# Rebalancing of PE-selected and Pool-gathered edge tiles in the first and last turns, a shift of the early MLP schedule, and a reordering of start-up loads, stray-edge reductions and base loads

A Trainium2 kernel in raw Bass, reviewed for correctness before it was run.

## The reference

~~~python
import numpy as np
import jax
import jax.numpy as jnp
def _softmax(x, axis=-1):
    return jax.nn.softmax(x, axis=axis)
def _gelu(x):
    return jax.nn.gelu(x, approximate=True)
def _silu(x):
    return jax.nn.silu(x)
def _sigmoid(x):
    return jax.nn.sigmoid(x)
def _layernorm(x, axis=-1, eps=1e-05):
    m = jnp.mean(x, axis=axis, keepdims=True)
    v = jnp.var(x, axis=axis, keepdims=True)
    return (x - m) / jnp.sqrt(v + eps)
def _scatter_add(tgt, idx, src, axis=0):
    return tgt.at[idx].add(src)
def _segment_sum(src, seg, n):
    return jax.ops.segment_sum(src, seg, n)
kernel_name = 'mk_gnn_preln_d1_gnn_r8_fca230'
def setup_inputs(seed: int=0):
    np.random.seed(seed)
    _w = jnp.asarray
    def _rec_inputs():
        import jax
        import jax.numpy as jnp
        _gk = jax.random.key(seed)
        x = -0.000202 + 1 * jax.random.normal(jax.random.fold_in(_gk, 1), (6250, 64), jnp.float32)
        _s = jax.random.randint(jax.random.fold_in(_gk, 2), (100000,), 0, 6250, jnp.int32)
        _d = jax.random.randint(jax.random.fold_in(_gk, 3), (100000,), 0, 6250, jnp.int32)
        _loop = jnp.arange(6250, dtype=jnp.int32)
        src = jnp.concatenate([_s, _d, _loop])
        dst = jnp.concatenate([_d, _s, _loop])
        _o = jnp.argsort(dst, stable=True)
        src = src[_o]
        dst = dst[_o]
        edge_attr_64 = -5.16925e-05 + 1.00005 * jax.random.normal(jax.random.fold_in(_gk, 11), (206250, 64), jnp.float32)
        return (x, src, dst, edge_attr_64)
    x, src, dst, edge_attr_64 = _rec_inputs()
    def _L0_gnn_setup():
        import jax, jax.numpy as jnp
        import numpy as np
        N_NODES = 12500
        N_EDGES = 200000
        D = 64
        key = jax.random.key(seed)
        ks = jax.random.split(key, 7)
        x = jax.random.normal(ks[0], (N_NODES, D), dtype=jnp.float32)
        edge_index = jax.random.randint(ks[1], (2, N_EDGES), 0, N_NODES, dtype=jnp.int64)
        edge_attr = jax.random.normal(ks[2], (N_EDGES, D), dtype=jnp.float32)
        s = 1.0 / np.sqrt(D)
        W1 = jax.random.normal(ks[3], (D, D), dtype=jnp.float32) * s
        b1 = jnp.zeros((D,), dtype=jnp.float32)
        W2 = jax.random.normal(ks[4], (D, D), dtype=jnp.float32) * s
        b2 = jnp.zeros((D,), dtype=jnp.float32)
        return {'x': x, 'edge_index': edge_index, 'edge_attr': edge_attr, 'W1': W1, 'b1': b1, 'W2': W2, 'b2': b2}
    _L0_gnn_all = _L0_gnn_setup()
    _L0_gnn_in = {k: v for k, v in _L0_gnn_all.items() if k in ('W1', 'b1', 'W2', 'b2')}
    del _L0_gnn_all
    return {'x': x, 'src': src, 'dst': dst, 'edge_attr_64': edge_attr_64, 'L0_gnn_W1': _L0_gnn_in['W1'], 'L0_gnn_b1': _L0_gnn_in['b1'], 'L0_gnn_W2': _L0_gnn_in['W2'], 'L0_gnn_b2': _L0_gnn_in['b2']}
def reference(x, src, dst, edge_attr_64, L0_gnn_W1, L0_gnn_b1, L0_gnn_W2, L0_gnn_b2):
    import jax
    import jax.numpy as jnp
    def _L0_gnn_ref(x, edge_index, edge_attr, W1, b1, W2, b2):
        import jax, jax.numpy as jnp
        import numpy as np
        N_NODES = 12500
        N_EDGES = 200000
        D = 64
        src = edge_index[0]
        dst = edge_index[1]
        msg = jax.nn.relu(x[src] + edge_attr)
        agg = jax.ops.segment_sum(msg, dst, num_segments=x.shape[0])
        h = x + agg
        h = jax.nn.relu(h @ W1 + b1)
        return h @ W2 + b2
    edge_index = jnp.stack([src, dst])
    h = jnp.maximum(_layernorm(x, axis=-1), 0.0)
    x = x + _L0_gnn_ref(h, edge_index, edge_attr_64, L0_gnn_W1, L0_gnn_b1, L0_gnn_W2, L0_gnn_b2)
    return x
_drawn_inputs = setup_inputs
def setup_inputs(seed=0):
    import zlib
    import numpy as np
    out = dict(_drawn_inputs(seed))
    spreads = {'L0_gnn_b1': (0.0, 0.8), 'L0_gnn_b2': (0.0, 0.8)}
    factors = {}
    for name, (base, spread) in spreads.items():
        noise = np.random.default_rng([zlib.crc32(name.encode()), seed]).standard_normal(out[name].shape)
        drawn = base * np.exp(spread * noise) if base else spread * noise
        out[name] = jnp.asarray(drawn.astype(out[name].dtype))
    for name, factor in factors.items():
        out[name] = (out[name] * factor).astype(out[name].dtype)
    return out
~~~

## The kernel before

This version passed the check below.

Parts that the change does not touch are left out, as marked.

~~~python
from contextlib import ExitStack
import numpy as np
import concourse.bass as bass
from concourse import mybir
from concourse.alu_op_type import AluOpType as ALU
ACT = mybir.ActivationFunctionType
F32 = mybir.dt.float32
I32 = mybir.dt.int32
AX_X = mybir.AxisListType.X
P = 128
D = 64
EPS = 1e-5
N_NODES = 6250
N_EDGES = 206250
NODES_PER_PART = -(-N_NODES // P)
NODES_PAD = NODES_PER_PART * P
GROUP = 7
N_GROUPS = NODES_PER_PART // GROUP
assert N_GROUPS * GROUP == NODES_PER_PART
TILES_PER_CHUNK = 13
CHUNK = TILES_PER_CHUNK * P
N_CHUNKS = -(-N_EDGES // CHUNK)
EDGES_PAD = N_CHUNKS * CHUNK
SLOTS = 4
TURNS = N_CHUNKS // SLOTS
assert TURNS * SLOTS == N_CHUNKS
STEP = round(P * N_NODES / N_EDGES)
MARGIN = 2 * STEP
SPAN = 5 * STEP
WIN = (TILES_PER_CHUNK - 1) * STEP + SPAN
AGG_COLS = MARGIN + NODES_PAD + WIN
BLOCK = 64
N_BLOCKS = NODES_PAD // BLOCK
BANK = 512
TURN_ROWS = (4, GROUP - 4)
FIRST_HALF = 4
POOL_CENTRES = (1, 3, 5)
STEP_COLS = GROUP * P // 2
EARLY_GROUPS = N_GROUPS - 1
EARLY_NODES = EARLY_GROUPS * GROUP * P
LAST_ROWS = 3
PARTS = [range(g * GROUP, (g + 1) * GROUP) for g in range(EARLY_GROUPS)] + \
    [range(EARLY_GROUPS * GROUP, NODES_PER_PART - LAST_ROWS), range(NODES_PER_PART - LAST_ROWS, NODES_PER_PART)]
PENULT = EARLY_GROUPS
LAST = PENULT + 1
LAST_NODES = PARTS[LAST][0] * P
LAST_CHUNK = -(-LAST_NODES * N_EDGES // (N_NODES * CHUNK)) + 4
STEPS = [(part, start, start + STEP_COLS) for part in range(EARLY_GROUPS) for start in (0, STEP_COLS)] + \
    [(part, 0, len(PARTS[part]) * P) for part in (PENULT, LAST)]
EARLY_CHUNK = -(-EARLY_NODES * N_EDGES // (N_NODES * CHUNK)) + 4
EARLY_TURNS = range(28, TURNS)
assert SLOTS * EARLY_TURNS[0] <= EARLY_CHUNK + 2
PE_TILES = (3, 4, 3, 4)
PE_FIRST = (2, 2, 3, 4)
PE_LAST = ((3, 3, 3, 3), (3, 2, 3, 2), (3, 2, 3, 3))
PE_MAX = max(PE_TILES)
PE_TURN = sum(PE_TILES)
assert PE_FIRST[-1] == PE_TILES[-1] and PE_MAX == max(*PE_FIRST, *PE_LAST[0], *PE_LAST[1], *PE_LAST[2])
CAND = GROUP
KEY_BLOCKS = N_GROUPS
CAND_BANKS = 4
F16 = mybir.dt.float16
BF16 = mybir.dt.bfloat16
SCALE = 2048.0
assert D ** 0.5 * SCALE < 65504
ROUND = 1.5 * 2.0 ** 23
def pe_tiles(t, u):
    if isinstance(t, int):
        return PE_FIRST[u] if t == 0 else PE_LAST[t - EARLY_TURNS[0]][u] if t in EARLY_TURNS else PE_TILES[u]
    return PE_TILES[u]
def pool_tiles(t, u):
    return TILES_PER_CHUNK - pe_tiles(t, u)
def pe_before(t, u, i=0):
    if isinstance(t, int):
        return sum(pe_tiles(c // SLOTS, c % SLOTS) for c in range(t * SLOTS + u)) + i
    return t * PE_TURN + (sum(PE_FIRST) - PE_TURN + sum(PE_TILES[:u]) + i)
def pool_through(t, u):
    if isinstance(t, int):
        return sum(pool_tiles(k, u) for k in range(t + 1))
    return t * pool_tiles(1, u) + pool_tiles(0, u)
def cand_bank(t, u, i):
    if isinstance(t, int) and t == 0:
        return (sum(PE_FIRST[:u]) + i + PE_TURN - sum(PE_FIRST)) % CAND_BANKS
    if isinstance(t, int) and t in EARLY_TURNS:
        return (pe_before(t, u, i) - pe_before(EARLY_TURNS[0], 0)) % CAND_BANKS
    return (sum(PE_TILES[:u]) + i) % CAND_BANKS
def bank_uses_before(t, u, i):
    if isinstance(t, int):
        used = [pe_before(k // SLOTS, k % SLOTS, j) + 1 for k in range(t * SLOTS + u + 1)
                for j in range(pe_tiles(k // SLOTS, k % SLOTS))
                if (k < t * SLOTS + u or j < i) and cand_bank(k // SLOTS, k % SLOTS, j) == cand_bank(t, u, i)]
        return used[-1] if used else None
    place = sum(PE_TILES[:u]) + i
    same = [q for q in range(place) if q % CAND_BANKS == place % CAND_BANKS]
    if same:
        return pe_before(t, 0, same[-1] + 1)
    return pe_before(t, 0, [q for q in range(PE_TURN) if q % CAND_BANKS == place % CAND_BANKS][-1] + 1 - PE_TURN)
EARLY_AT = EARLY_CHUNK + 4
assert EARLY_AT + EARLY_GROUPS < N_CHUNKS and N_CHUNKS - SLOTS < LAST_CHUNK < N_CHUNKS
def early_first(c):
    return c - EARLY_AT if 0 <= c - EARLY_AT < EARLY_GROUPS else None
PENULT_STEP, LAST_STEP = len(STEPS) - 2, len(STEPS) - 1
def steps_through(part):
    return sum(p <= part for p, _, _ in STEPS)
def early_second(c):
    return early_first(c - 1)
def build(nc, x_rows, x_cols, src_t, src_keys, src_cands, dst_t, base_t, edges_t, w1, b1, w2, b2, out):
    h_table = nc.dram_tensor("h_table", [NODES_PAD, D], F32, kind="Internal").ap()
    h_store = h_table.rearrange("(a p b) d -> p a (b d)", a=N_GROUPS, p=P)
    key_table = nc.dram_tensor("key_table", [P, P * PE_MAX], F16, kind="Internal").ap()
    with ExitStack() as ctx:
        def sb(name, shape, dt=F32):
            return ctx.enter_context(nc.sbuf_tensor(name, shape, dt))
        def sem(name):
            return ctx.enter_context(nc.semaphore(name))
        xh = sb("xh", [P, 2 * NODES_PER_PART, D])
        x_a = xh[:, 0:NODES_PER_PART, :]
        h_a = xh[:, NODES_PER_PART:, :]
        edge_sum, rest = [x_a.rearrange("p j d -> p (j d)")[:, i * TILES_PER_CHUNK * D:(i + 1) * TILES_PER_CHUNK * D]
                          .rearrange("p (r d) -> p r d", d=D) for i in range(2)]
        z1 = h_a[0:D + 1].rearrange("p j d -> p (j d)")[:, 0:4 * STEP_COLS].rearrange("p (k n) -> p k n", k=2)
# ... lines 122 to 145 left out
        rel_0 = sb("rel_0", [P, N_CHUNKS, TILES_PER_CHUNK], I32)
        rel = sb("rel", [P, N_CHUNKS, TILES_PER_CHUNK], I32)
        rel_max = sb("rel_max", [P, 1])
        rel_min = sb("rel_min", [P, 1])
        low = sb("low", [P, 1])
        outside = sb("outside", [P, 1])
# ... lines 152 to 157 left out
        onehot = [sb(f"onehot{u}", [P, TILES_PER_CHUNK, WIN], BF16) for u in range(SLOTS)]
        src_k = sb("src_k", [P, P * PE_MAX], I32)
        key_h = sb("key_h", [P, P * PE_MAX], F16)
        src_c = sb("src_c", [P, N_CHUNKS, PE_MAX], I32)
# ... lines 162 to 184 left out
        ps = [ctx.enter_context(nc.psum_tensor(f"ps{i}", [P, BANK], F32)) for i in range(4)]
        ps_cand = [ctx.enter_context(nc.psum_tensor(f"ps_cand{i}", [P, BANK], F32)) for i in range(CAND_BANKS)]
        x_loaded = [sem(f"x_loaded{g}") for g in range(N_GROUPS)]
        meta_loaded = sem("meta_loaded")
        keys_loaded = sem("keys_loaded")
        dve_sums = sem("dve_sums")
        agg_zeroed = sem("agg_zeroed")
# ... lines 192 to 274 left out
        def first(t):
            return isinstance(t, int) and t == 0
        def back(t, u, n):
            return (t, u - n) if u >= n else (t - 1, u - n + SLOTS)
# ... lines 279 to 293 left out
        def rest_of_top(u):
            return nc.vector.scalar_tensor_tensor(out=rest, in0=edge_sum, scalar=0.0, in1=msg[u][:, :, 0, :],
                                                  op0=ALU.max, op1=ALU.subtract)
        def middle_part(u):
            return nc.scalar.activation(msg[u][:, :, 1, :], rest, ACT.Copy)
# ... lines 299 to 316 left out
            nc.scalar.activation(z1[0:D, part % 2, start:stop], bank[0:D, 0:stop - start], ACT.Relu,
                                 bias=b1_sb[:, 0:1]).then_inc(ready, 1)
        def second_layer(part, bank, ready, done, last_read):
            nc.tensor.wait_ge(ready, steps_through(part))
            if last_read is not None:
                nc.tensor.wait_ge(*last_read)
            for i in range(len(PARTS[part])):
                last = nc.tensor.matmul(bank[:, i * D:(i + 1) * D], z1[:, part % 2, i * P:(i + 1) * P],
                                        w2_sb[:, :], start=True, stop=True)
            last.then_inc(done, 1)
        def part_rows(part):
            return slice(PARTS[part][0], PARTS[part][-1] + 1)
        def add_residual(part, bank, done, ready):
            nc.vector.wait_ge(done, part + 1)
            nc.vector.tensor_tensor(out_sb[:, part_rows(part), :], x_b[:, part_rows(part), :],
                                    bank[:, 0:len(PARTS[part]) * D].rearrange("p (j d) -> p j d", d=D),
                                    ALU.add).then_inc(ready, 1)
        def store_out(part, ready, stored):
            nc.sync.wait_ge(ready, part + 1)
            nc.sync.dma_start(out[:, part_rows(part), :], out_sb[:, part_rows(part), :]).then_inc(stored, 16)
        block = ctx.enter_context(nc.Block())
        @block.sync
        def _(sp):
            for g in range(0, N_GROUPS, 2):
                sp.dma_start(x_a[:, group_rows(g), :], x_rows[:, g, :, :]).then_inc(x_loaded[g], 16)
            for u in range(SLOTS):
                sp.dma_start(idx[u][:, :], src_t[u]).then_inc(idx_loaded[u], 16)
            sp.wait_ge(keys_made, 1)
            sp.dma_start(key_table, key_h[:, :]).then_inc(keys_stored, 16)
            sp.wait_ge(keys_stored, 16)
            for u in range(SLOTS):
                sp.dma_start(key[u][:, :], key_table[u].partition_broadcast(P)).then_inc(key_loaded[u], 16)
            for g in range(N_GROUPS):
                sp.wait_ge(h_ready, g + 1)
                sp.dma_start(h_store[:, g, :], h_a[:, group_rows(g), :].rearrange("p b d -> p (b d)")
                             ).then_inc(h_stored, 16)
            for u in range(SLOTS):
                sp.dma_start(edge[u][:, :, :], edges_t[u]).then_inc(edge_loaded[u], 16)
            sp.dma_start(b1_sb[:, :], b1).then_inc(weights_loaded, 16)
            for half in range(2):
                sp.dma_start(w1_sb[half * D:(half + 1) * D, :], w1).then_inc(weights_loaded, 16)
            sp.dma_start(w2_sb[0:D, :], w2).then_inc(weights_loaded, 16)
            sp.dma_start(w2_sb[D:D + 1, :], b2).then_inc(weights_loaded, 16)
            sp.dma_start(x_b[:, :, :], x_cols).then_inc(weights_loaded, 16)
            def load_chunk(t, u):
                row = bass.ds(t * SLOTS + u, 1)
                sp.wait_ge(keyhot_ready, t * SLOTS + (u + 1 - SLOTS))
# ... lines 364 to 369 left out
                sp.dma_start(edge[u][:, :, :], edges_t[row].rearrange("c p r d -> (c p) r d")
                             ).then_inc(edge_loaded[u], 16)
            with sp.Fori(1, EARLY_TURNS[0]) as t:
                for u in range(SLOTS):
                    load_chunk(t, u)
            for t in EARLY_TURNS:
                for u in range(SLOTS):
                    load_chunk(t, u)
# ... lines 378 to 392 left out
        def _(pool):
# ... lines 394 to 408 left out
            pool.wait_ge(place_step, 1)
            nc.gpsimd.tensor_tensor(rel[:, :, :], rel_0[:, :, :],
                                    tile_start[:, :].unsqueeze(1).to_broadcast([P, N_CHUNKS, TILES_PER_CHUNK]),
                                    ALU.subtract).then_inc(places_made, 1)
            pool.wait_ge(h_stored, 16 * N_GROUPS)
            for u in range(SLOTS):
                pool.wait_ge(idx_loaded[u], 16)
                gather_rows(u, pool_tiles(0, u), gathered[u])
            def gather_chunk(t, u):
                pool.wait_ge(idx_loaded[u], t * 16 + 16)
                pool.wait_ge(summed, t * SLOTS + (u + 1 - SLOTS))
                pool.sem_inc(slot_taken, 1)
                gather_rows(u, pool_tiles(t, u), gathered[u])
            with pool.Fori(1, EARLY_TURNS[0]) as t:
                for u in range(SLOTS):
                    gather_chunk(t, u)
            for t in EARLY_TURNS:
                for u in range(SLOTS):
                    gather_chunk(t, u)
            pool.wait_ge(flag_ready, 1)
            flag = pool.value_load(outside_i[0:1, 0:1], min_val=0, max_val=P)
            with pool.If(flag > 0):
                with pool.Fori(0, N_CHUNKS) as c:
                    pool.wait_ge(g_free, c + 1)
                    pool.wait_ge(g_idx_loaded, c * 16 + 16)
                    pool.sem_inc(slot_taken, 1)
                    gather_rows(0, TILES_PER_CHUNK, g_gathered)
        @block.scalar
        def _(act):
            act.dma_start(src_k[:, :], src_keys).then_inc(keys_loaded, 16)
            for g in range(1, N_GROUPS, 2):
                act.dma_start(x_a[:, group_rows(g), :], x_rows[:, g, :, :]).then_inc(x_loaded[g], 16)
            act.dma_start(src_c[:, :, :], src_cands).then_inc(meta_loaded, 16)
            act.dma_start(dst_i[:, :, :], dst_t).then_inc(meta_loaded, 16)
            act.dma_start(base_i[:, :], base_t.partition_broadcast(P)).then_inc(meta_loaded, 16)
            act.wait_ge(consts_made, 1)
            nc.scalar.activation(root_seen[:, :], eps_col[:, :], ACT.Sqrt)
            for g in range(N_GROUPS):
                if g in POOL_CENTRES:
                    act.wait_ge(centred_by_pool, POOL_CENTRES.index(g) + 1)
                else:
                    act.wait_ge(centred, g + 1 - sum(k < g for k in POOL_CENTRES))
                nc.scalar.activation(x_sq[:, group_rows(g), :], x_a[:, group_rows(g), :], ACT.Square
                                     ).then_inc(squared, 1)
            for groups in (range(FIRST_HALF), range(FIRST_HALF, N_GROUPS)):
                j = slice(groups[0] * GROUP, (groups[-1] + 1) * GROUP)
                act.wait_ge(summed_sq, groups[-1] + 1)
                nc.scalar.activation(row_std[:, j], row_ssq[:, j], ACT.Sqrt, bias=eps_col[:, 0:1],
                                     scale=1.0 / D).then_inc(std_ready, 1)
            agg_rows = agg[0:D, MARGIN:MARGIN + NODES_PAD].rearrange("d (a p b) -> d a b p", a=N_GROUPS, b=GROUP)
            for g in range(N_GROUPS):
                act.wait_ge(h_ready, g + 1)
                nc.scalar.activation(table_hi[:, g, :, :], h_a[:, group_rows(g), :].rearrange("p b d -> p d b"),
                                     ACT.Copy, scale=SCALE).then_inc(table_hi_made, 1)
                for bank, n in enumerate(TURN_ROWS):
                    b = sum(TURN_ROWS[:bank])
                    act.wait_ge(turned, g * len(TURN_ROWS) + bank + 1)
                    nc.scalar.activation(agg_rows[:, g, b:b + n, :],
                                         ps[bank][0:D, 0:n * P].rearrange("d (b p) -> d b p", p=P),
                                         ACT.Copy).then_inc(turned_copied, 1)
            def round_chunk(t, u, between=None):
                act.wait_ge(summed, t * SLOTS + (u + 1))
                top_part(u).then_inc(top_ready, 1)
                if between is not None:
                    for k in (2 * between, 2 * between + 1):
                        first_relu(k, ps[2 + k % 2], layer1_done, z1_ready)
                act.wait_ge(rest_ready, t * SLOTS + (u + 1))
                middle_part(u).then_inc(middle_ready, 1)
            with act.Fori(0, EARLY_TURNS[0]) as t:
                for u in range(SLOTS):
                    round_chunk(t, u)
            act.wait_ge(table_made, N_GROUPS)
            act.wait_ge(masks_made, 1)
            nc.scalar.activation(z1[D:D + 1, :, :].rearrange("p k n -> p (k n)"),
                                 cand_mask[D:D + 1, :, :].rearrange("p t b -> p (t b)")[:, 0:4 * STEP_COLS],
                                 ACT.Copy, scale=0.0, bias=1.0).then_inc(ones_made, 1)
            act.wait_ge(weights_loaded, 16 * 6)
            for t in EARLY_TURNS:
                for u in range(SLOTS):
                    round_chunk(t, u, early_first(t * SLOTS + u + 1))
            first_relu(PENULT_STEP, ps[2], layer1_done, z1_ready)
            act.wait_ge(flag_ready, 1)
            flag = act.value_load(outside_i[0:1, 0:1], min_val=0, max_val=P)
            with act.If(flag > 0):
                with act.Fori(0, N_CHUNKS) as c:
                    act.wait_ge(g_summed, c + 1)
                    top_part(0).then_inc(g_top, 1)
                    act.wait_ge(g_rest, c + 1)
                    middle_part(0).then_inc(g_middle, 1)
                for k in range(LAST_STEP):
# ... lines 499 to 501 left out
        def _(dve):
            steps = [0]
            def then(ins):
                steps[0] += 1
                ins.then_inc(dve_step, 1)
# ... lines 507 to 513 left out
            nc.vector.tensor_copy(iota_pf[:, :], iota_p[:, :])
            then(nc.vector.tensor_copy(iota_f[:, :], iota_i[:, :]))
            nc.vector.tensor_scalar(ident[:, :], iota_f[:, :], iota_pf[:, 0:1], None,
                                    ALU.is_equal).then_inc(ident_made, 1)
            def quotient(out, steps_of, n):
                then(nc.vector.tensor_scalar(steps_of[0], n, 1.0 / CAND, -(CAND // 2) / CAND, ALU.mult, ALU.add))
                then(nc.vector.tensor_scalar(steps_of[1], steps_of[0], ROUND, None, ALU.add))
                return nc.vector.tensor_scalar(out, steps_of[1], -ROUND, None, ALU.add)
            dve.wait_ge(keys_loaded, 16)
            quotient(key_h[:, :], quot_k, src_k[:, :]).then_inc(keys_made, 1)
            def compare_keys(t, u):
                n = pe_tiles(t, u) * P
# ... lines 526 to 532 left out
            def means(g):
# ... lines 534 to 536 left out
                if g not in POOL_CENTRES:
                    dve.wait_ge(mean_ready, g + 1)
                    centre(nc.vector, g).then_inc(centred, 1)
            for g in range(N_GROUPS):
                dve.wait_ge(x_loaded[g], 16)
                nc.vector.tensor_reduce(row_sum[:, group_rows(g)], x_a[:, group_rows(g), :], AX_X,
                                        ALU.add).then_inc(dve_sums, 1)
                if g >= 1:
                    means(g - 1)
            means(N_GROUPS - 1)
            for g in range(N_GROUPS):
                dve.wait_ge(squared, g + 1)
                nc.vector.tensor_reduce(row_ssq[:, group_rows(g)], x_sq[:, group_rows(g), :], AX_X,
                                        ALU.add).then_inc(summed_sq, 1)
            for half, groups in enumerate((range(FIRST_HALF), range(FIRST_HALF, N_GROUPS))):
                j = slice(groups[0] * GROUP, (groups[-1] + 1) * GROUP)
                dve.wait_ge(std_ready, half + 1)
                then(nc.vector.reciprocal(row_rstd[:, j], row_std[:, j]))
                for g in groups:
                    dve.wait_ge(squared, g + 1)
                    nc.vector.scalar_tensor_tensor(
                        out=h_a[:, group_rows(g), :], in0=x_a[:, group_rows(g), :], scalar=0.0,
                        in1=row_rstd[:, group_rows(g)].unsqueeze(2).to_broadcast([P, GROUP, D]),
                        op0=ALU.max, op1=ALU.mult).then_inc(h_ready, 1)
            compare_keys(0, 0)
            for g in range(N_GROUPS):
                dve.wait_ge(table_hi_made, g + 1)
                nc.vector.scalar_tensor_tensor(out=table_lo[:, g, :, :],
                                               in0=h_a[:, group_rows(g), :].rearrange("p b d -> p d b"), scalar=SCALE,
                                               in1=table_hi[:, g, :, :], op0=ALU.mult, op1=ALU.subtract
                                               ).then_inc(table_made, 1)
            def candidate_masks(chunks):
                tiles = slice(chunks.start * PE_MAX, chunks.stop * PE_MAX)
                n = tiles.stop - tiles.start
                return nc.vector.tensor_tensor(cand_mask[:, tiles, :],
                                               cand[:, chunks, :].rearrange("p c r -> p (c r)").unsqueeze(2)
                                               .to_broadcast([P, n, CAND]),
                                               iota_f[:, 0:CAND].unsqueeze(1).to_broadcast([P, n, CAND]),
                                               ALU.is_equal)
            def candidate_numbers():
                then(nc.vector.tensor_copy(src_cf[:, :, :], src_c[:, :, :]))
                then(quotient(quot_c0[:, :, :], (quot_c0[:, :, :], quot_c1[:, :, :]), src_cf[:, :, :]))
                then(nc.vector.scalar_tensor_tensor(out=cand[:, :, :], in0=quot_c0[:, :, :], scalar=-float(CAND),
                                                    in1=src_cf[:, :, :], op0=ALU.mult, op1=ALU.add))
            def outside_edges():
                then(nc.vector.tensor_reduce(rel_max[:, :], rel[:, :, :], mybir.AxisListType.XY, ALU.max))
                then(nc.vector.tensor_reduce(rel_min[:, :], rel[:, :, :], mybir.AxisListType.XY, ALU.min))
                then(nc.vector.tensor_copy(base_f[:, :], base_i[:, :]))
                then(nc.vector.tensor_reduce(early_base[:, :], base_f[:, EARLY_CHUNK:], AX_X, ALU.min))
                then(nc.vector.tensor_reduce(last_base[:, :], base_f[:, LAST_CHUNK:], AX_X, ALU.min))
                then(nc.vector.tensor_scalar(low[:, :], rel_min[:, :], 0.0, None, ALU.is_lt))
                then(nc.vector.scalar_tensor_tensor(out=outside_0[:, :], in0=rel_max[:, :], scalar=float(SPAN),
                                                    in1=low[:, :], op0=ALU.is_ge, op1=ALU.max))
                then(nc.vector.scalar_tensor_tensor(out=outside_1[:, :], in0=early_base[:, :],
                                                    scalar=float(EARLY_NODES + MARGIN), in1=outside_0[:, :],
                                                    op0=ALU.is_lt, op1=ALU.max))
                nc.vector.scalar_tensor_tensor(out=outside[:, :], in0=last_base[:, :],
                                               scalar=float(LAST_NODES + MARGIN), in1=outside_1[:, :],
                                               op0=ALU.is_lt, op1=ALU.max).then_inc(outside_ready, 1)
            def combine(t, u, between=None):
                c = t * SLOTS + u
                for i in range(pe_tiles(t, u)):
                    buf = cand_bank(t, u, i)
                    mask = cand_mask[:, bass.ds(c * PE_MAX + (PE_MAX - pe_tiles(t, u) + i), 1), :]
                    dve.wait_ge(cands_ready, pe_before(t, u, i) + 1)
                    nc.vector.tensor_tensor(picked[i][:, :, :],
                                            ps_cand[buf][:, 0:D * CAND].rearrange("p (d b) -> p d b", b=CAND),
                                            mask.to_broadcast([P, D, CAND]), ALU.mult).then_inc(masked, 1)
                if between is not None:
                    add_residual(between, ps[3], layer2_done, out_ready)
# ... lines 607 to 610 left out
                nc.vector.tensor_tensor(onehot[u][:, :, 0:SPAN], iota_grid(SPAN),
                                        rel[:, bass.ds(c, 1), :].rearrange("p c r -> p (c r)").unsqueeze(2)
                                        .to_broadcast([P, TILES_PER_CHUNK, SPAN]),
                                        ALU.is_equal).then_inc(onehot_ready, 1)
# ... lines 615 to 628 left out
            def take_lowest(t, u):
                dve.wait_ge(middle_ready, t * SLOTS + u + 1)
                lowest_part(u).then_inc(msg_ready, 1)
            def window_base(t, u):
                return dve.value_load(base_i[0:1, bass.ds(t * SLOTS + u, 1)], min_val=0, max_val=N_NODES - 1)
            def accumulate(t, u, base=None):
                if base is None:
                    base = window_base(t, u)
                dve.wait_ge(scattered, t * SLOTS + u + 1)
                dve.wait_ge(accumulated, t * SLOTS + u + 1)
# ... lines 639 to 651 left out
                if since >= 4:
                    accumulate(*back(t, u, 4))
            dve.wait_ge(meta_loaded, 16 * 3)
            candidate_numbers()
            then(candidate_masks(slice(0, SLOTS)))
            dve.wait_ge(places_made, 1)
            compare_keys(0, 1)
            combine(0, 0)
            candidate_masks(slice(SLOTS, N_CHUNKS)).then_inc(masks_made, 1)
            sum_edges(0, 0)
            chunk(0, 2, since=2)
            chunk(0, 3, since=3)
            nc.vector.memset(agg[0:D, 0:MARGIN], 0.0)
            dve.wait_ge(turned_copied, N_GROUPS * len(TURN_ROWS))
            dve.wait_ge(agg_zeroed, 1)
            nc.vector.memset(agg[0:D, MARGIN + NODES_PAD:], 0.0).then_inc(accumulated, 1)
            with dve.Fori(1, EARLY_TURNS[0]) as t:
                for u in range(SLOTS):
                    chunk(t, u)
            dve.wait_ge(weights_loaded, 16 * 6)
            for t in EARLY_TURNS:
                for u in range(SLOTS):
                    chunk(t, u, between=early_second(t * SLOTS + u - 1))
                    if (t, u) == (EARLY_TURNS[0], 0):
                        outside_edges()
                    if (t, u) == (EARLY_TURNS[0], 1):
                        dve.wait_ge(outside_counted, 1)
                        nc.vector.tensor_copy(outside_i[0:1, 0:1], ps[2][0:1, 0:1]).then_inc(flag_ready, 1)
            combine(TURNS - 1, SLOTS - 1)
            take_rest(TURNS - 1, SLOTS - 2)
            sum_edges(TURNS - 1, SLOTS - 1)
            take_lowest(TURNS - 1, SLOTS - 2)
            bases = [window_base(TURNS - 1, u) for u in range(SLOTS)]
            accumulate(TURNS - 1, 0, bases[0])
            take_rest(TURNS - 1, SLOTS - 1)
            accumulate(TURNS - 1, 1, bases[1])
            take_lowest(TURNS - 1, SLOTS - 1)
            for u in range(2, SLOTS):
                accumulate(TURNS - 1, u, bases[u])
            dve.wait_ge(accumulated, 1 + N_CHUNKS)
            add_residual(PENULT, ps[3], layer2_done, out_ready)
            dve.wait_ge(flag_ready, 1)
            flag = dve.value_load(outside_i[0:1, 0:1], min_val=0, max_val=P)
            with dve.If(flag > 0):
                dve.wait_ge(out_stored, 16 * LAST)
                nc.vector.tensor_scalar(stray_lo[:, :, :], rel[:, :, :], 0.0, None, ALU.is_lt).then_inc(g_step, 1)
                dve.wait_ge(g_step, 1)
                nc.vector.scalar_tensor_tensor(out=stray[:, :, :], in0=rel[:, :, :], scalar=float(SPAN),
                                               in1=stray_lo[:, :, :], op0=ALU.is_ge, op1=ALU.max).then_inc(g_step, 1)
                dve.wait_ge(g_step, 2)
                nc.vector.scalar_tensor_tensor(out=stray_lo[:, :, :], in0=dst_i[:, :, :], scalar=1.0,
                                               in1=stray[:, :, :], op0=ALU.add, op1=ALU.mult).then_inc(g_step, 1)
                dve.wait_ge(g_step, 3)
                nc.vector.tensor_scalar(stray[:, :, :], stray_lo[:, :, :], -1.0, None, ALU.add).then_inc(g_step, 1)
                dve.wait_ge(g_step, 4)
                nc.vector.memset(stray_lo[:, 0, 0:1], 0.0).then_inc(g_free, 1)
# ... lines 708 to 736 left out
        def _(pe):
            def turn_h():
                pe.wait_ge(ident_made, 1)
                for g in range(N_GROUPS):
                    pe.wait_ge(h_ready, g + 1)
                    for bank, n in enumerate(TURN_ROWS):
# ... lines 743 to 748 left out
            def candidates(t, u, between=None):
                c = t * SLOTS + u
                pe.wait_ge(keyhot_ready, c + 1)
                for i in range(pe_tiles(t, u)):
                    if i == 1 and between is not None:
                        second_layer(between, ps[3], z1_ready, layer2_done, None)
                    bank = ps_cand[cand_bank(t, u, i)]
# ... lines 756 to 758 left out
                    for a in range(KEY_BLOCKS):
                        if first(t) and u == 0 and i == 0:
                            pe.wait_ge(table_made, a + 1)
                        for half in (table_hi, table_lo):
                            last = nc.tensor.matmul(bank[:, 0:D * CAND], keyhot[u % 2][:, a, i * P:(i + 1) * P],
                                                    half[:, a, :, :].rearrange("p d b -> p (d b)"),
                                                    start=(a == 0 and half is table_hi),
                                                    stop=(a == KEY_BLOCKS - 1 and half is table_lo))
                    last.then_inc(cands_ready, 1)
            def scatter_chunk(t, u):
                c = t * SLOTS + u
                pe.wait_ge(onehot_ready, c + 1)
                if u >= 2 or not first(t):
                    pe.wait_ge(accumulated, c)
                pe.wait_ge(msg_ready, c + 1)
                scatter(u, window_hots(u), ps[u % 2], scattered)
            turn_h()
            candidates(0, 0)
            pe.wait_ge(zeros_made, SLOTS)
            candidates(0, 1)
            candidates(0, 2)
            pe.wait_ge(turned_copied, N_GROUPS * len(TURN_ROWS))
            candidates(0, 3)
            scatter_chunk(0, 0)
            with pe.Fori(1, EARLY_TURNS[0]) as t:
                for u in range(SLOTS):
                    candidates(t, u)
                    scatter_chunk(*back(t, u, 3))
            for t in EARLY_TURNS:
                for u in range(SLOTS):
                    c = t * SLOTS + u
                    candidates(t, u, early_second(c))
                    scatter_chunk(*back(t, u, 3))
                    if (t, u) == (EARLY_TURNS[0], 0):
                        pe.wait_ge(outside_ready, 1)
                        nc.tensor.matmul(ps[2][0:1, 0:1], outside[:, :], ones_col[:, :], start=True,
                                         stop=True).then_inc(outside_counted, 1)
                    g = early_first(c)
                    if g == 0:
                        pe.wait_ge(accumulated, 1 + EARLY_CHUNK)
                        pe.wait_ge(flag_ready, 1)
                        pe.wait_ge(weights_loaded, 16 * 6)
                        pe.wait_ge(ones_made, 1)
                    if g is not None:
                        for k in (2 * g, 2 * g + 1):
                            first_layer(k, ps[2 + k % 2], layer1_done, (out_ready, g) if k % 2 and g else None)
            scatter_chunk(TURNS - 1, 1)
            pe.wait_ge(accumulated, 1 + LAST_CHUNK)
            first_layer(PENULT_STEP, ps[2], layer1_done, None)
            scatter_chunk(TURNS - 1, 2)
            scatter_chunk(TURNS - 1, 3)
            second_layer(PENULT, ps[3], z1_ready, layer2_done, (out_ready, EARLY_GROUPS))
            flag = pe.value_load(outside_i[0:1, 0:1], min_val=0, max_val=P)
            pe.wait_ge(accumulated, 1 + N_CHUNKS)
            with pe.If(flag > 0):
                with pe.Fori(0, N_CHUNKS) as c:
                    pe.wait_ge(g_msg, c + 1)
# ... lines 816 to 829 left out
def kernel(x, src, dst, edge_attr_64, L0_gnn_W1, L0_gnn_b1, L0_gnn_W2, L0_gnn_b2):
# ... lines 831 to 837 left out
    src_pe = src.reshape(N_CHUNKS, TILES_PER_CHUNK, P)[:, -PE_MAX:]
    src_keys = np.zeros((P, PE_MAX * P), np.int32)
    src_keys[:N_CHUNKS] = src_pe.reshape(N_CHUNKS, PE_MAX * P)
    dst = np.concatenate([np.asarray(dst), np.asarray(dst)[N_EDGES - 1:].repeat(extra)])
    edges = np.full((EDGES_PAD, D), -1e30, np.float32)
    edges[:N_EDGES] = np.asarray(edge_attr_64)
    arrays = {
        "x_rows": x_pad.reshape(N_GROUPS, P, GROUP, D).transpose(1, 0, 2, 3),
        "x_cols": x_pad.reshape(NODES_PER_PART, P, D).transpose(1, 0, 2),
        "src_t": src.reshape(N_CHUNKS, TILES_PER_CHUNK, P).transpose(0, 2, 1),
        "src_keys": src_keys,
        "src_cands": src_pe.transpose(2, 0, 1),
        "dst_t": dst.reshape(N_CHUNKS, TILES_PER_CHUNK, P).transpose(2, 0, 1),
# ... lines 851 to 859 left out
    args = [nc.dram_tensor(name, a.shape, mybir.dt.from_np(a.dtype), kind="ExternalInput").ap()
            for name, a in arrays.items()]
    args.append(nc.dram_tensor("out", [P, NODES_PER_PART, D], F32, kind="ExternalOutput").ap())
# ... lines 863 to 866 left out
~~~

## The change

The change retunes how many tiles per chunk the TensorEngine looks up by one-hot matmul and how many Pool gathers, giving PE more work in the first turn and less in the last. The early MLP steps begin one chunk later. The stray-edge reductions are spread over three chunks of turn 28 so that they do not delay one chunk. The key load and the node loads swap issuing queues so that the keys arrive first on SP, and the last window bases are loaded earlier so that the tail of the kernel waits less.

~~~diff
--- before.py
+++ after.py
@@ -50,10 +50,10 @@
 EARLY_CHUNK = -(-EARLY_NODES * N_EDGES // (N_NODES * CHUNK)) + 4
 EARLY_TURNS = range(28, TURNS)
 assert SLOTS * EARLY_TURNS[0] <= EARLY_CHUNK + 2
 PE_TILES = (3, 4, 3, 4)
-PE_FIRST = (2, 2, 3, 4)
-PE_LAST = ((3, 3, 3, 3), (3, 2, 3, 2), (3, 2, 3, 3))
+PE_FIRST = (3, 3, 3, 4)
+PE_LAST = ((3, 4, 3, 4), (3, 2, 3, 2), (2, 2, 2, 2))
 PE_MAX = max(PE_TILES)
 PE_TURN = sum(PE_TILES)
 assert PE_FIRST[-1] == PE_TILES[-1] and PE_MAX == max(*PE_FIRST, *PE_LAST[0], *PE_LAST[1], *PE_LAST[2])
 CAND = GROUP
@@ -94,9 +94,9 @@
     same = [q for q in range(place) if q % CAND_BANKS == place % CAND_BANKS]
     if same:
         return pe_before(t, 0, same[-1] + 1)
     return pe_before(t, 0, [q for q in range(PE_TURN) if q % CAND_BANKS == place % CAND_BANKS][-1] + 1 - PE_TURN)
-EARLY_AT = EARLY_CHUNK + 4
+EARLY_AT = EARLY_CHUNK + 5
 assert EARLY_AT + EARLY_GROUPS < N_CHUNKS and N_CHUNKS - SLOTS < LAST_CHUNK < N_CHUNKS
 def early_first(c):
     return c - EARLY_AT if 0 <= c - EARLY_AT < EARLY_GROUPS else None
 PENULT_STEP, LAST_STEP = len(STEPS) - 2, len(STEPS) - 1
@@ -336,9 +336,10 @@
             nc.sync.dma_start(out[:, part_rows(part), :], out_sb[:, part_rows(part), :]).then_inc(stored, 16)
         block = ctx.enter_context(nc.Block())
         @block.sync
         def _(sp):
-            for g in range(0, N_GROUPS, 2):
+            sp.dma_start(src_k[:, :], src_keys).then_inc(keys_loaded, 16)
+            for g in range(1, N_GROUPS, 2):
                 sp.dma_start(x_a[:, group_rows(g), :], x_rows[:, g, :, :]).then_inc(x_loaded[g], 16)
             for u in range(SLOTS):
                 sp.dma_start(idx[u][:, :], src_t[u]).then_inc(idx_loaded[u], 16)
             sp.wait_ge(keys_made, 1)
@@ -434,10 +435,9 @@
                     pool.sem_inc(slot_taken, 1)
                     gather_rows(0, TILES_PER_CHUNK, g_gathered)
         @block.scalar
         def _(act):
-            act.dma_start(src_k[:, :], src_keys).then_inc(keys_loaded, 16)
-            for g in range(1, N_GROUPS, 2):
+            for g in range(0, N_GROUPS, 2):
                 act.dma_start(x_a[:, group_rows(g), :], x_rows[:, g, :, :]).then_inc(x_loaded[g], 16)
             act.dma_start(src_c[:, :, :], src_cands).then_inc(meta_loaded, 16)
             act.dma_start(dst_i[:, :, :], dst_t).then_inc(meta_loaded, 16)
             act.dma_start(base_i[:, :], base_t.partition_broadcast(P)).then_inc(meta_loaded, 16)
@@ -577,11 +577,13 @@
                 then(nc.vector.tensor_copy(src_cf[:, :, :], src_c[:, :, :]))
                 then(quotient(quot_c0[:, :, :], (quot_c0[:, :, :], quot_c1[:, :, :]), src_cf[:, :, :]))
                 then(nc.vector.scalar_tensor_tensor(out=cand[:, :, :], in0=quot_c0[:, :, :], scalar=-float(CAND),
                                                     in1=src_cf[:, :, :], op0=ALU.mult, op1=ALU.add))
+            def largest_place():
+                then(nc.vector.tensor_reduce(rel_max[:, :], rel[:, :, :], mybir.AxisListType.XY, ALU.max))
+            def smallest_place():
+                then(nc.vector.tensor_reduce(rel_min[:, :], rel[:, :, :], mybir.AxisListType.XY, ALU.min))
             def outside_edges():
-                then(nc.vector.tensor_reduce(rel_max[:, :], rel[:, :, :], mybir.AxisListType.XY, ALU.max))
-                then(nc.vector.tensor_reduce(rel_min[:, :], rel[:, :, :], mybir.AxisListType.XY, ALU.min))
                 then(nc.vector.tensor_copy(base_f[:, :], base_i[:, :]))
                 then(nc.vector.tensor_reduce(early_base[:, :], base_f[:, EARLY_CHUNK:], AX_X, ALU.min))
                 then(nc.vector.tensor_reduce(last_base[:, :], base_f[:, LAST_CHUNK:], AX_X, ALU.min))
                 then(nc.vector.tensor_scalar(low[:, :], rel_min[:, :], 0.0, None, ALU.is_lt))
@@ -671,18 +673,18 @@
             dve.wait_ge(weights_loaded, 16 * 6)
             for t in EARLY_TURNS:
                 for u in range(SLOTS):
                     chunk(t, u, between=early_second(t * SLOTS + u - 1))
-                    if (t, u) == (EARLY_TURNS[0], 0):
-                        outside_edges()
-                    if (t, u) == (EARLY_TURNS[0], 1):
+                    if t == EARLY_TURNS[0] and u < 3:
+                        (largest_place, smallest_place, outside_edges)[u]()
+                    if (t, u) == (EARLY_TURNS[0], 3):
                         dve.wait_ge(outside_counted, 1)
                         nc.vector.tensor_copy(outside_i[0:1, 0:1], ps[2][0:1, 0:1]).then_inc(flag_ready, 1)
             combine(TURNS - 1, SLOTS - 1)
             take_rest(TURNS - 1, SLOTS - 2)
+            bases = [window_base(TURNS - 1, u) for u in range(SLOTS)]
             sum_edges(TURNS - 1, SLOTS - 1)
             take_lowest(TURNS - 1, SLOTS - 2)
-            bases = [window_base(TURNS - 1, u) for u in range(SLOTS)]
             accumulate(TURNS - 1, 0, bases[0])
             take_rest(TURNS - 1, SLOTS - 1)
             accumulate(TURNS - 1, 1, bases[1])
             take_lowest(TURNS - 1, SLOTS - 1)
@@ -788,9 +790,9 @@
                 for u in range(SLOTS):
                     c = t * SLOTS + u
                     candidates(t, u, early_second(c))
                     scatter_chunk(*back(t, u, 3))
-                    if (t, u) == (EARLY_TURNS[0], 0):
+                    if (t, u) == (EARLY_TURNS[0], 2):
                         pe.wait_ge(outside_ready, 1)
                         nc.tensor.matmul(ps[2][0:1, 0:1], outside[:, :], ones_col[:, :], start=True,
                                          stop=True).then_inc(outside_counted, 1)
                     g = early_first(c)
~~~

## The check

The check is the build for the chip, then a run in the instruction-level simulator with its race detector on. The run must end, and the outputs must be finite and agree with the reference within bounds. The ways it can end:

A. it passes
B. a data race: two accesses to the same memory (SBUF, PSUM or DRAM) that nothing orders, a PSUM bank conflict among them
C. a semaphore race: a wait that different increments can meet, or an increment or clear that is not ordered with a wait and can change what the wait sees
D. deadlock or hang: instructions wait on each other for ever, whether the build finds the cycle, the simulator stops, or the run times out
E. NaN or inf turns up in an output or on the way
F. wrong values: finite, but they differ from the reference by more than the check allows
G. a read of memory that was never written or still holds another tile's data, or an access out of bounds
H. the build refuses the kernel: no space, an operand or instruction that the hardware rules do not allow, or a check of the builder such as low-precision accumulation
I. the chip stops the program with an error

## The review, before the run

The constants are N_CHUNKS = 124, TURNS = 31, EARLY_CHUNK = 111, LAST_CHUNK = 121 and EARLY_TURNS = 28..30. EARLY_AT moves from 115 to 116.

**Candidate banks, first turn.** `PE_FIRST` now sums to 13, so turn 0 starts at bank 14 − 13 = 1 and ends at bank 1. The steady turns also end at bank 1. For t = 1 the symbolic `bank_uses_before` gives 12, 13, 10 and 11 for banks 0 to 3. The last uses in turn 0 are indices 11, 12, 9 and 10, so these counts are exact.

The loop reaches back into turn 0 as (t-1, 3). `pe_before` gives 9 there, the tile count is 4, and the banks are (10+i)%4. All three agree with turn 0, because `PE_FIRST[-1] == PE_TILES[-1]`. `pool_through` at t = 1 gives 20, 19, 20 and 18, which matches 10+10, 10+9, 10+10 and 9+9.

**Candidate banks, last turns.** These are plain Python integers. The banks run in sequence from `pe_before(28, 0)`, and the wait is the count of the true last use. Turn 28 place 0 reuses bank 0 from (27, 3, 2). DVE masks that tile in `chunk(28, 0)`, after `compare_keys(28, 0)`, so there is no cycle.

**Start-up order.** `candidates(0, 0)` takes three free banks. `candidates(0, 1)` takes the fourth, then needs `masked` ≥ 1 and ≥ 2. DVE issues `compare_keys(0, 1)` before `combine(0, 0)`, so PE can advance and no loop forms.

**Slot tiles changing owner.** Slot 0 goes from 10 gathered tiles in turn 29 to 11 in turn 30. `pool.wait_ge(summed, t * SLOTS + (u + 1 - SLOTS))` is 117 there, so chunk 116 has been read. Eleven gathered tiles already occurred in the earlier version.

**Early MLP range.** First layers run at PE chunks 116..121 and second layers at 117..122. ReLUs run in ACT chunks 115..120, and residuals in DVE chunks 118..123. Part 5's residual falls on DVE chunk 123, the last one, so the shift just fits. The assert `EARLY_AT + EARLY_GROUPS < N_CHUNKS` would also admit 117, which would lose that residual, but 116 does not. Second layers are issued at `i == 1`; every chunk has at least two tiles, so none is skipped.

**ps[2], ps[3] and z1.**
- `second_layer` waits for `z1_ready`, so ACT has read both banks.
- The odd first-layer step waits for `(out_ready, g)`, supplied by the residual in DVE `chunk(c+1)`, which needs only `candidates(c)` from that PE iteration.
- The z1 half for part g was last read by `second_layer(g-2)`, one PE iteration earlier. ACT waits for the later `layer1_done`.
- In the tail, `first_layer(PENULT_STEP)` needs accumulate(120). That needs scatter(120), which PE issued before it.

**Stray-edge flag.** `rel_max` and `rel_min` are written after chunks 112 and 113 through `then` and read after 114. PE waits for `outside_ready` at c = 114, after `candidates(114)` and scatter(111). DVE `chunk(114)` needs only candidates(113) and scatter(110). The copy from `ps[2]` follows chunk 115 and waits for `outside_counted`. PE reuses `ps[2]` at c = 116 behind `pe.wait_ge(flag_ready, 1)`.

**Loads.** Groups 1, 3, 5 are now on SP and 0, 2, 4, 6 on ACT, each with its own semaphore. `src_k` is issued on SP before SP waits for `keys_made`, so SP does not block its own producer. The three `meta_loaded` DMAs are unchanged.

**Bases, numerics, space.** `base_i` is constant after `meta_loaded`, so the earlier `window_base` loads read the same values. Moving tiles between gather and the hi/lo one-hot path uses mechanisms that already ran. No buffer is added and `PE_MAX` stays 4.

**Least trusted place.** The SP output stores are in omitted lines. If they were interleaved by chunk index, a shift of `EARLY_AT` could drop one. `store_out` takes a part number and waits on `out_ready`, so stores independent of chunk index are likelier.

A 89%, B 3%, C 1%, D 3%, E 0.5%, F 2%, G 0.5%, H 0.7%, I 0.3%.

Forecast: A

## The result

The version passed the check.

## Which parts matter

Each of these was run through the same check:

- the change without its part at lines 54 to 55 (from `PE_FIRST = (2, 2, 3, 4)`) of the kernel before: passed the check
- the change without its part at lines 98 to 98 (from `EARLY_AT = EARLY_CHUNK + 4`) of the kernel before: passed the check
- the change without its part at lines 340 to 439 (from `for g in range(0, N_GROUPS, 2):`) of the kernel before: passed the check

## Why

The changed version passed. It also passed without the new tile counts, without the `EARLY_AT` shift, and without the queue swap. None of these three parts is needed by the rest. The split reductions and the earlier base loads were in all four versions.

**Bank counts from turn 0 into the loop.** `PE_FIRST` sums to 13, so `(sum(PE_FIRST[:u]) + i + PE_TURN - sum(PE_FIRST)) % CAND_BANKS` starts at bank 1 and ends at bank 1, where a steady turn also ends. At t = 1 the symbolic waits for banks 0 to 3 are 12, 13, 10 and 11. The last uses in turn 0 are tile indices 11, 12, 9 and 10, so each count is exact.

The offset follows the sum. With the old start of 3 frozen in, turn 0 would end at bank 3. Bank 1's last use would then be index 10, while the loop waited for 13 (not run). That is a stricter wait, and although bank 2's wait of 10 and bank 3's wait of 11 would stand against last uses at indices 11 and 12, PE passes the wait for 13 before both; what would break is the loop's `combine` of (0, 3), which reads banks (10+i)%4 while turn 0 would have put those tiles in banks 0 to 3.

**Two tiles per chunk at the end.** `second_layer` is issued at `if i == 1 and between is not None:`. Turn 30 has two tiles in each chunk, so i = 1 exists for chunks 120 to 122, where second layers still run. A count of 1 would skip one. DVE's `dve.wait_ge(done, part + 1)` would then have no increment to meet it (not run).

**Early MLP shift.** First layers, ReLUs, second layers and residuals all derive from `early_first` and `early_second`, so they move together. Their relative order is the one that passed before. What had to be checked is the fixed end:
- Part 5 takes its second layer at PE chunk 122.
- Its residual comes at DVE chunk 123, the last.

The assert would also admit 117. Part 5's residual would then fall on chunk 124, which does not exist, and `out_ready` would stop at 5. In the tail, PE waits for 6 before the `PENULT` second-layer matmuls. DVE's next `out_ready` increment stands behind the `layer2_done` of those matmuls, so neither would move (not run).

**Stray-edge flag.** DVE computes `outside` after chunk 114, and PE waits for `outside_ready` at c = 114, after `candidates(114)` and `scatter_chunk` of 111. The tail shows that DVE's chunk c combines chunk c − 1, so chunk 114 needs `candidates(113)`, already issued.

Had the PE condition stayed at `(EARLY_TURNS[0], 0)`, PE would wait at c = 112 for `outside_ready`. DVE's increment comes after chunk 114, whose combine needs `candidates(113)`. PE issues those after that wait, so the two would block each other (not run).

The `ps[2]` copy after chunk 115 is ordered before the first layer by `pe.wait_ge(flag_ready, 1)`. The run with `EARLY_AT` left at 115 shows that this also holds one chunk earlier. The three calls sit in an unrolled turn and keep the order and number of `then` increments.

**Loads.** Each node group has its own `x_loaded[g]`, so the queue does not matter. `src_k` is issued on SP before `sp.wait_ge(keys_made, 1)`. Placed after it, SP would wait for keys that DVE makes only once `keys_loaded` arrives (not run).

**Tiles changing owner.** `pool.wait_ge(summed, t * SLOTS + (u + 1 - SLOTS))` keeps a gather behind the sum of the slot's previous chunk, whatever the tile count.

**Not settled.** No run leaves out the split reductions or the moved `window_base` loads alone. The body of `chunk` and some of the buffer sizes are in omitted lines, so the order inside a chunk rests on the printed tail and on the passes. Whether the stray-edge branch ran is not shown.

## On a chip

The pass does not show that the retuned split or the queue swap saves time on a chip. The Trainium skill's page "DMA: Bandwidth & Descriptors" says that SP and ACT transfers share the same 16 DMA engines and that issuing from several engines at once saves only sequencer issue time, so any gain would have to be measured.

## The review in hindsight

The forecast was right. It was decided by working the bank counts out at t = 1 and by following `outside_ready` against the order of `candidates` and `scatter_chunk` on PE.

Two statements were loose. "Eleven gathered tiles already occurred in the earlier version" holds for slots 0, 1 and 3 only: `PE_FIRST[2]`, `PE_TILES[2]` and every old `PE_LAST` entry for slot 2 were 3, so slot 2 gathered ten tiles. Turn 30 is its first gather of eleven. The `summed` wait covers the order, and the run shows that it fits.

The remark that 117 "would lose that residual" stopped short: with `(out_ready, EARLY_GROUPS)` in the tail, the outcome by the code would be a hang. The doubt about the SP output stores was closed by the run.

## What to carry to other kernels

When tile counts per trip are retuned, recompute the semaphore counts at the seams between the peeled first turn, the symbolic loop and the unrolled last turns, and check that work tied to an inner index still has that index. When a staged schedule is shifted, count its last stage against the final trip, since an assert on an earlier stage may admit a shift that drops the last. When a producer moves to a later trip, check that its consumer does not wait before issuing what the producer needs.
